# A change to a kernel

A Trainium2 kernel in Tile. Each change is traced through the code before it is run; then its result is given, and at the end why.

## The inputs

The reference program's inputs, by name, type and shape:

~~~text
L0_attn_x: float32 [4, 512, 256]
L0_attn_W_K: float32 [16, 128, 256]
L0_attn_W_Q: float32 [16, 128, 256]
L0_attn_W_V: float32 [16, 128, 256]
L0_attn_W_O: float32 [256, 2048]
L0_ffn_down_w: float32 [256, 128]
L0_ffn_down_b: float32 [128]
L0_ffn_up_w: float32 [128, 256]
L0_ffn_up_b: float32 [256]
L0_ffn_router_w: float32 [256, 8]
L0_ffn_router_b: float32 [8]
L0_ffn_shared_w1: float32 [128, 128]
L0_ffn_shared_b1: float32 [128]
L0_ffn_shared_w2: float32 [128, 128]
L0_ffn_shared_b2: float32 [128]
L0_ffn_core_w: float32 [256, 256]
L0_ffn_core_b: float32 [256]
L0_ffn_e0_w1: float32 [128, 128]
L0_ffn_e0_b1: float32 [128]
L0_ffn_e0_w2: float32 [128, 128]
L0_ffn_e0_b2: float32 [128]
L0_ffn_e1_w1: float32 [128, 256]
L0_ffn_e1_b1: float32 [256]
L0_ffn_e1_w2: float32 [256, 128]
L0_ffn_e1_b2: float32 [128]
L0_ffn_e2_w1: float32 [128, 384]
L0_ffn_e2_b1: float32 [384]
L0_ffn_e2_w2: float32 [384, 128]
L0_ffn_e2_b2: float32 [128]
L0_ffn_e3_w1: float32 [128, 512]
L0_ffn_e3_b1: float32 [512]
L0_ffn_e3_w2: float32 [512, 128]
L0_ffn_e3_b2: float32 [128]
L0_ffn_e4_w1: float32 [128, 128]
L0_ffn_e4_b1: float32 [128]
L0_ffn_e4_w2: float32 [128, 128]
L0_ffn_e4_b2: float32 [128]
L0_ffn_e5_w1: float32 [128, 256]
L0_ffn_e5_b1: float32 [256]
L0_ffn_e5_w2: float32 [256, 128]
L0_ffn_e5_b2: float32 [128]
L0_ffn_e6_w1: float32 [128, 384]
L0_ffn_e6_b1: float32 [384]
L0_ffn_e6_w2: float32 [384, 128]
L0_ffn_e6_b2: float32 [128]
L0_ffn_e7_w1: float32 [128, 512]
L0_ffn_e7_b1: float32 [512]
L0_ffn_e7_w2: float32 [512, 128]
L0_ffn_e7_b2: float32 [128]
L0_c: float32 [4, 256]
L0_wmod: float32 [256, 1536]
~~~

## The kernel

This version passes the check below. Parts that the changes do not touch are left out, as marked.

~~~python
from contextlib import ExitStack
from itertools import chain
import numpy as np
import concourse.bass as bass
import concourse.tile as tile
from concourse import mybir
from concourse.bass import ts
from concourse.masks import make_causal_mask, make_identity
from concourse._compat import with_exitstack
F32 = mybir.dt.float32
F32R = mybir.dt.float32r
I32 = mybir.dt.int32
AF = mybir.ActivationFunctionType
ALU = mybir.AluOpType
AX = mybir.AxisListType
PSUM = bass.MemoryType.PSUM
P = 128
B, S, D = 4, 512, 256
H, DH = 16, 128
NT = S // P
DC = D // P
HG = 4
NG = H // HG
L = 128
HID = (128, 256, 384, 512, 128, 256, 384, 512)
E = len(HID)
NCH = sum(HID) // P
COST_LAMBDA = 1e-07
LN_EPS = 1e-05
SCALE = 1.0 / DH**0.5
MASKED = -1e10
BIG = 3e38
ORDER = (3, 2, 0, 6, 4, 5, 1, 7)
PLACE = tuple(sum(HID[:e]) // P + c for e in ORDER for c in range(HID[e] // P))
def runs(blocks):
    out = []
    for x in blocks:
        if out and x == sum(out[-1]):
            out[-1][1] += 1
        else:
            out.append([x, 1])
    return out
N1, N2 = 0, NCH
UNITS = {
# ... lines 45 to 51 left out
DOWN_AT = (2 * NCH + 8) * P
C_B1, C_B2, C_DOWN = 0, NCH + 1, NCH + 1 + E + 1
C_END = C_DOWN + 1
R_ROUTER, R_COST, R_DESC = 2 * D, 2 * D + E, 2 * D + 2 * E
R_END = R_DESC + E
E_AT = (256, 0, 384, 768)
E_STEP = 384
E_END = 1280
R = 32
NB = P // R
PAIR_AT = (0, 4, 7, 9)
PAIRS = 10
X = PAIRS * R
X_LAST = PAIR_AT[NT - 1] * R
LAG = 3
FFN_LAG = 3
PLACES = 256
WARM = 14
FIRST_UNITS = (
# ... lines 71 to 76 left out
LOAD_AT = {
# ... lines 78 to 83 left out
ZERO_AT = 22
# ... lines 85 to 99 left out
):
    nc = tc.nc
    const = ctx.enter_context(tc.tile_pool(name="const", bufs=1))
    work = ctx.enter_context(tc.tile_pool(name="work", bufs=2))
    small = ctx.enter_context(tc.tile_pool(name="small", bufs=2))
    psum = ctx.enter_context(tc.tile_pool(name="psum", bufs=2, space=PSUM))
    dram = ctx.enter_context(tc.tile_pool(name="dram", bufs=1, space=bass.MemoryType.DRAM))
    def mm3(o, w, m, start: bool, stop: bool):
        (wh, wl), (mh, ml) = w, m
        nc.tensor.matmul(o, lhsT=wl, rhs=mh, start=start, stop=False)
        nc.tensor.matmul(o, lhsT=wh, rhs=ml, start=False, stop=False)
        nc.tensor.matmul(o, lhsT=wh, rhs=mh, start=False, stop=stop)
    def f32(a: bass.AP) -> bass.AP:
        return a.bitcast(F32)
    def rest(eng, lo, full, hi):
        return eng.tensor_tensor(lo, full, f32(hi), ALU.subtract)
    ctx.enter_context(tc.manual_schedule(engines={mybir.EngineType.PE}))
    xs = []
    for b in range(B):
        xs.append(const.tile([P, NT, D], F32, tag=f"x{b}", name=f"x{b}"))
    def load_x(b: int, pieces: int = 1):
        n = NT // pieces
        for i in range(pieces):
            r0 = b * S + i * n * P
            nc.sync.dma_start(
                xs[b][:, i * n : (i + 1) * n, :],
                x[r0 : r0 + n * P, :].rearrange("(t p) d -> p t d", p=P),
            )
    ct = const.tile([P, C_END], F32, tag="cols", name="cols")
    nc.scalar.dma_start(ct, cols)
    b1 = ct[:, C_B1:C_B2]
    cT = const.tile([P, DC, B], F32, tag="cT", name="cT")
# ... lines 132 to 134 left out
    def load_wm(n: int):
        for c in range(DC):
            tag = ("zh", "zl")[c]
            wm[n, c] = work.tile([P, 512], F32, tag=tag, name=f"wmod_{n}_{c}", bufs=3)
            nc.sync.dma_start(wm[n, c], wmod[ts(c, P), ts(n, 512)])
    def load_runs(to: bass.AP, src: list):
        at = 0
        for a in src:
            nc.sync.dma_start(to[:, at : at + a.shape[-1]], a)
            at += a.shape[-1]
    recent_dma: list = [None]
    def stage_unit(src, nm: str):
        st = work.tile([P, 512], F32, tag="stage", name=f"st_{nm}")
        recent_dma[0] = nc.sync.dma_start(st, src).ins
        return st
    def load_unit(src, nm: str, early: bool = False, by=nc.gpsimd):
        return part_unit(stage_unit(src, nm), nm, early, by)
    def part_unit(st, nm: str, early: bool, by=nc.gpsimd):
        u = const.tile([P, 2, 512], F32R, tag="wu", name=nm, bufs=10)
        hi, lo = u[:, 0], u[:, 1]
        if early:
            nc.scalar.copy(hi, st)
        else:
            nc.gpsimd.tensor_scalar(hi, st, 1.0, 1.0, ALU.mult, ALU.mult)
        if by is not None:
            rest(by, lo, st, hi)
        return hi, lo
    def part(u, at: int, n: int):
        return u[0][:, at : at + n], u[1][:, at : at + n]
    later: dict[int, list] = {}
# ... lines 165 to 168 left out
    def load_wf(u: str):
        wf_u[u] = const.tile([P, 8 * P], F32, tag="wu", name=f"wf_{u}", bufs=10)
        load_runs(wf_u[u], [wf[:, at * P : (at + n) * P] for at, n in runs(UNITS[u])])
# ... lines 172 to 181 left out
    def stage_first():
        if first_units:
            nm, i, n, place = first_units.pop(0)
            units, src = {"wqk": (wqk_u, wqk), "wv": (wv_u, wv), "wo": (wo_u, wo)}[nm]
            first_staged.append((n, place, units, i, f"{nm}{i}", stage_unit(src[i], f"{nm}{i}")))
    def part_first(n: int, place: int):
        while first_staged and first_staged[0][:2] == (n, place):
            _, _, units, i, nm, st = first_staged.pop(0)
            units[i] = part_unit(st, nm, True)
            stage_first()
    stage_first()
    rt = const.tile([P, R_END - R_ROUTER], F32, tag="rows", name="rows")
    nc.sync.dma_start(rt, rows[R_ROUTER:].partition_broadcast(P))
    router_w = const.tile([P, DC, E], F32, tag="router", name="router")
# ... lines 196 to 198 left out
    minus_half = const.tile([P, NT], F32, tag="minus_half", name="minus_half")
    nc.gpsimd.memset(minus_half, -0.5)
    ident = const.tile([P, P], F32, tag="ident", name="ident")
    make_identity(nc, ident)
    mask = const.tile([P, NT, P], F32, tag="mask", name="mask")
# ... lines 204 to 210 left out
    def keep_warm(n: int, tag: str):
        pw = psum.tile([P, P], F32, tag=tag, name=f"pw_{tag}", bufs=1)
        for _ in range(n):
            nc.tensor.matmul(pw, lhsT=zeros, rhs=zeros, start=True, stop=True)
    keep_warm(WARM, "av")
    sc_e = small.tile([P, DC, B], F32, bufs=1, tag="silu_e", name="sc_e")
    sc = small.tile([P, DC, B], F32, bufs=1, tag="silu", name="sc")
    def mod_w(c: int, f: int, n: int) -> bass.AP:
        return wm[f // 512, c][:, f % 512 : f % 512 + n]
    modT = const.tile([P, 8, B], F32, tag="modT", name="modT")
    def by_column(pt, f: int, at: int):
        for i in range(4):
            for c in range(DC):
                nc.tensor.matmul(
                    pt[:, at + i, :],
                    lhsT=mod_w(c, f + i % 2 * P + (i // 2) * (D if at == 0 else 3 * D), P),
                    rhs=sc[:, c, :],
                    start=(c == 0),
                    stop=(c == DC - 1),
                )
    def set_modulation(which: int, pt):
        m = modT[:, 4 * which : 4 * which + 4, :]
        nc.vector.tensor_copy(m[:, :2, :], pt[:, :2, :])
        nc.vector.tensor_scalar(m[:, 2:, :], pt[:, 2:4, :], 1.0, None, ALU.add)
    gates_d = dram.tile([B, 2, D], F32, tag="gates", name="gates_d")
    GATES = B * 2 * DC
    def second_modulation():
        pt = psum.tile([P, 8, B], F32, tag="pj", name="pt_mod_1", bufs=3)
# ... lines 239 to 241 left out
        sgn, mag, g = (
            small.tile([P, GATES], F32, bufs=1, tag=f"gate_{k}", name=f"g_{k}") for k in "smg"
# ... lines 244 to 252 left out
    def store_gates():
        pg = psum.tile([GATES, P], F32, tag="pj", name="pg", bufs=3)
        nc.tensor.transpose(pg, gates_at[0], ident)
        rows_g = work.tile([GATES, P], F32, tag="tmp", name="g_rows")
        nc.vector.tensor_copy(rows_g, pg)
        nc.sync.dma_start(gates_d.rearrange("b i (c p) -> (b i c) p", p=P), rows_g)
    def gate_rows(b: int, which: int):
        t = const.tile([P, D], F32, tag=f"gate{b}", name=f"gate_{b}_{which}")
        nc.sync.dma_start(t, gates_d[b, which].partition_broadcast(P))
        return t
    def normed(b: int, which: int):
        st = small.tile([P, NT, 6], F32, tag="st", name=f"st_{b}_{which}")
        mv = small.tile([P, NT, 2], F32, tag="mv", name=f"mv_{b}_{which}")
# ... lines 266 to 271 left out
        rstd = small.tile([P, NT], F32, tag="rstd", name=f"rstd_{b}_{which}")
        on_pool(nc.gpsimd.tensor_scalar, rstd, mv[:, :, 1], LN_EPS, 1.0, ALU.add, ALU.mult)
        on_pool(nc.gpsimd.tensor_tensor, rstd, rstd, minus_half, ALU.pow)
        for _ in range(2 if which else 5):
            yield
        xn = xns[b, which] = work.tile([P, DC, NT, P], F32, tag="xn", name=f"xn_{b}_{which}", bufs=1)
# ... lines 278 to 292 left out
    def modulated(b: int, which: int):
        xn = xns[b, which]
        if which:
            h2[b] = const.tile([P, DC, S], F32, tag=f"hTh{b}", name=f"h2_{b}")
        else:
            hi = const.tile([P, DC, S], F32R, tag=f"hTh{b}", name=f"hTh_{b}")
            lo = const.tile([P, DC, S], F32R, tag=f"hTl{b}", name=f"hTl_{b}")
            hT[b] = hi, lo
        whole = []
        def turn(c: int):
            ptr = psum.tile([P, S], F32, tag="pj", name=f"ptn_{b}_{which}_{c}", bufs=3)
            for t in range(NT):
                nc.tensor.transpose(ptr[:, ts(t, P)], xn[:, c, t, :], ident)
            whole.append(ptr)
        def scaled(c: int):
            ptr = whole[c]
            to = h2[b][:, c, :] if which else ptr
            scale = modT[:, 4 * which + 2 + c, b : b + 1]
            shift = modT[:, 4 * which + c, b : b + 1]
            if c:
                nc.scalar.activation(to, ptr, AF.Identity, bias=shift, scale=scale)
            else:
                nc.vector.tensor_scalar(to, ptr, scale, shift, ALU.mult, ALU.add)
        def parts(c: int):
            nc.scalar.copy(hi[:, c, :], whole[c])
            recent["turned"] = rest(nc.vector, lo[:, c, :], whole[c], hi[:, c, :]).ins
# ... lines 319 to 326 left out
    def all_of(f, *args):
        for _ in f(*args):
            pass
    def norm_batch(b: int, which: int):
        all_of(normed, b, which)
    def gate_attention(b: int):
        gate_a[b] = gate_rows(b, 0)
    def values(b: int, pr: int, u: int):
        hh, hl = hT[b]
        if u == 0:
            vs[b, pr] = (
                work.tile([P, NT - 1, 2 * DH], F32R, tag="vh", name=f"vh_{b}_{pr}", bufs=3),
                work.tile([P, NT - 1, 2 * DH], F32R, tag="vl", name=f"vl_{b}_{pr}", bufs=3),
                work.tile([P, 2 * DH], F32, tag="vf", name=f"vf_{b}_{pr}", bufs=3),
            )
        vh, vl, vf = vs[b, pr]
        pv = psum.tile([P, 2, 2 * DH], F32, tag="pj", name=f"pv_{b}_{pr}_{u}", bufs=3)
# ... lines 344 to 359 left out
    def project(b: int, h: int, w: int):
        hh, hl = hT[b]
        nm = "qk"[w]
        pp = psum.tile([P, S], F32, tag="pj", name=f"p{nm}_{b}_{h}", bufs=3)
# ... lines 364 to 372 left out
    def projected(b: int, h: int, w: int, pp):
        nm = "qk"[w]
        f = 0 if w else P
        first = work.tile([P, P], F32, tag=f"{nm}f", name=f"{nm}f_{b}_{h}")
        hi = work.tile([P, S - f], F32R, tag=f"{nm}h", name=f"{nm}h_{b}_{h}")
        lo = work.tile([P, S - f], F32R, tag=f"{nm}l", name=f"{nm}l_{b}_{h}")
        nc.scalar.copy(first, pp[:, :P])
        nc.scalar.copy(hi, pp[:, f:])
        rest(nc.vector, lo, pp[:, f:], hi)
        return first, hi, lo
    def weights(b: int, h: int, q, k):
        e = work.tile([P, E_END], F32, tag="e", name=f"e_{b}_{h}")
        nm = small.tile([P, NT], F32, tag="nmax", name=f"nmax_{b}_{h}", bufs=4)
        tot = small.tile([P, NT], F32, tag="tot", name=f"tot_{b}_{h}", bufs=4)
        inv = small.tile([P, NT], F32, tag="inv", name=f"inv_{b}_{h}", bufs=4)
        for t in range(NT):
            n = (t + 1) * P
            ps = psum.tile([P, S], F32, tag="sc", name=f"ps_{b}_{h}_{t}")
# ... lines 391 to 413 left out
    def turned(b: int, h: int, e):
        tb = work.tile([P, NB, X], F32, tag="T", name=f"T_{b}_{h}")
# ... lines 416 to 426 left out
        moved = dram.tile([NB, R, NB, X], F32, tag="moved", name=f"moved_{b}_{h}")
# ... lines 428 to 431 left out
        aT = work.tile([P, NB, X], F32, tag="aT", name=f"aT_{b}_{h}", bufs=3)
        recent["moved"] = nc.sync.dma_start(aT, moved.rearrange("i s a x -> (i s) a x")).ins
        return aT
    def parted(b: int, h: int, aT):
        hi = work.tile([P, NB, X_LAST], F32R, tag="aTh", name=f"aTh_{b}_{h}")
        full = aT[:, :, :X_LAST]
        nc.scalar.copy(hi, full)
        lo = full.bitcast(F32R)
        if last_heads:
            rest(nc.vector, lo, full, hi)
        else:
            rest(nc.gpsimd, lo, full, hi)
        return hi, lo, aT[:, :, X_LAST:]
    def mixed(b: int, h: int, aT):
# ... lines 446 to 448 left out
        pz = psum.tile([P, NB, NT, R], F32, tag="av", name=f"pz_{b}_{h}", bufs=1)
# ... lines 450 to 453 left out
        zh = work.tile([P, S], F32R, tag="zh", name=f"zh_{b}_{h}", bufs=3)
        zl = work.tile([P, S], F32R, tag="zl", name=f"zl_{b}_{h}", bufs=3)
# ... lines 456 to 467 left out
    def on_pool(f, *args):
        with ExitStack() as behind:
            for ins in pool_order:
                behind.enter_context(tc.issue_after(ins))
            done_last = f(*args).ins
        if in_order:
            pool_order[:] = [done_last]
    def pair(a: bass.AP) -> bass.AP:
        return a.unsqueeze(1).to_broadcast([P, 2, a.shape[-1]])
    outs: dict[tuple[int, int], list] = {}
    def project_out(b: int, h: int, z):
        g, j = h // HG, h % HG
        if j == 0:
            outs[b, g] = [
                psum.tile([P, 2, D], F32, tag=f"po{u}", name=f"po_{b}_{g}_{u}", bufs=1)
                for u in range(NT // 2)
            ]
        for u, po in enumerate(outs[b, g]):
# ... lines 486 to 494 left out
            if j == HG - 1:
                tmp = work.tile([P, 2, D], F32, tag="tmp", name=f"tmp_{b}_{g}_{u}")
# ... lines 497 to 503 left out
    def per_token(a: bass.AP) -> bass.AP:
        return a.unsqueeze(2).to_broadcast([P, NT, E])
    def per_tile(a: bass.AP, n: int = NT) -> bass.AP:
        return a.unsqueeze(1).to_broadcast([P, n, a.shape[-1]])
    dtok: dict[int, bass.AP] = {}
    logits: dict[int, bass.AP] = {}
    def down(b: int, also: str = ""):
        dtok[b] = work.tile(
# ... lines 512 to 517 left out
        lg = logits[b] = small.tile([P, NT, E], F32, tag="r_lg", name=f"r_lg_{b}{also}", bufs=2)
        for u in range(NT // 2):
            pd = psum.tile([P, 2, L + E], F32, tag="pj", name=f"pd_{b}_{u}{also}", bufs=3)
# ... lines 521 to 533 left out
    def route(b: int):
        def t2(nm):
            return small.tile([P, NT], F32, tag=f"r_{nm}", name=f"r_{nm}_{b}", bufs=2)
        def t3(nm):
            return small.tile([P, NT, E], F32, tag=f"r_{nm}", name=f"r_{nm}_{b}", bufs=2)
        lg, s = logits[b], t3("s")
        m, sm, f, g2 = (t2(nm) for nm in ("m", "sm", "f", "g2"))
        hot = hot2[b] = small.tile([P, 2, NT, E], F32, tag="hot", name=f"hot_{b}", bufs=2)
        g = gates2[b] = small.tile([P, 2, NT], F32, tag="g", name=f"g_{b}", bufs=B)
        g1 = g[:, 0]
        def top(to):
            nc.vector.tensor_reduce(m, lg, AX.X, ALU.max)
            nc.vector.tensor_tensor(lg, lg, per_token(m), ALU.subtract)
            yield
            nc.vector.scalar_tensor_tensor(s, lg, 0.0, per_tile(desc), op0=ALU.is_ge, op1=ALU.mult)
            nc.vector.tensor_reduce(f, s, AX.X, ALU.max)
            yield
            nc.vector.tensor_tensor(to, s, per_token(f), ALU.is_equal)
        def from_tanh(to, spare):
            nc.vector.tensor_scalar(spare, to, -1.0, 1.0, ALU.mult, ALU.add)
            nc.vector.reciprocal(spare, spare)
            yield
            nc.vector.scalar_tensor_tensor(to, to, 1.0, spare, op0=ALU.add, op1=ALU.mult)
# ... lines 557 to 563 left out
        mn = mine[b] = small.tile([P, NT, E], F32, tag="mine", name=f"mine_{b}", bufs=2)
# ... lines 565 to 584 left out
    tri = const.tile([P, P], F32, tag="tri", name="tri")
    one = const.tile([P, 1], F32, tag="one", name="one")
    ones = one.to_broadcast([P, P])
    over = const.tile([P, B], F32, tag="over", name="over")
    table = [dram.tile([E * S, L], F32, tag=f"table{b}", name=f"table{b}") for b in range(B)]
    given = [dram.tile([E * S, L], F32, tag=f"given{b}", name=f"given{b}") for b in range(B)]
    def order_constants():
# ... lines 592 to 602 left out
        pb = psum.tile([P, L], F32, tag="pj", name="pdb", bufs=3)
# ... lines 604 to 611 left out
    HALF = E * PLACES
    ZERO_ROWS = 6
# ... lines 614 to 627 left out
    def turn_hidden(b: int, to, also: str = ""):
        pt = psum.tile([P, S], F32, tag="pj", name=f"ptk_{b}{also}", bufs=3)
        for t in range(NT):
            nc.tensor.transpose(pt[:, ts(t, P)], dtok[b][:, t, :], ident)
        dF[b] = to
        nc.scalar.copy(to, pt)
    HIDDEN_TAG = ("vh", "vl")
    def hidden_tile(b: int):
        return work.tile([P, S], F32, tag=HIDDEN_TAG[b % 2], name=f"dF_{b}", bufs=3)
    def place(b: int):
        pp = psum.tile([P, NT, E], F32, tag="pj", name=f"pp_{b}", bufs=3)
# ... lines 639 to 649 left out
        pos = small.tile([P, NT, E], F32, tag="r_half", name=f"pos_{b}", bufs=2)
# ... lines 651 to 656 left out
        at = hot2[b]
        nc.vector.tensor_tensor(at, at, pos.unsqueeze(1).to_broadcast([P, 2, NT, E]), ALU.mult)
        yield
        at_sum = small.tile([P, 2, NT], F32, tag="at_sum", name=f"at_sum_{b}", bufs=2)
        nc.vector.tensor_reduce(at_sum, at, AX.X, ALU.add)
        places[b] = small.tile([P, 2 * NT], I32, tag="places", name=f"places_{b}", bufs=B)
        nc.vector.tensor_copy(places[b], at_sum.rearrange("p k t -> p (k t)"))
        most = small.tile([P, E], F32, tag="most", name=f"most_{b}", bufs=2)
# ... lines 665 to 668 left out
    def bring(b: int):
        brought: list = []
        for t in range(NT):
            if t and not in_order:
                yield
            for k in range(2):
# ... lines 675 to 692 left out
    def w1(i: int):
        return wf_u["first0" if i < 8 else "first1" if i < 16 else "mixed"][:, ts(i % 8, P)]
    def w2(i: int):
        u, at = ("second0", i) if i < 8 else ("second1", i - 8) if i < 16 else ("mixed", i - 12)
        return wf_u[u][:, ts(at, P)]
    cvec = const.tile([P, 1], F32, tag="cvec", name="cvec")
    CHUNKS = [(e, c, HID[e] // P) for e in ORDER for c in range(HID[e] // P)]
    rest_state: dict[str, bass.AP] = {}
    def constant():
        gb = rest_state["gb"] = small.tile([P, NCH], F32, tag="gb", name="gb", bufs=1)
        nc.scalar.activation(gb, b1[:, :NCH], AF.Gelu)
        total = rest_state["b2"] = small.tile([P, 1], F32, tag="b2s", name="b2s", bufs=1)
        nc.vector.tensor_reduce(total, ct[:, C_B2 : C_B2 + E], AX.X, ALU.add)
        nc.vector.scalar_tensor_tensor(
            total, ct[:, C_B2 + E : C_B2 + E + 1], 0.1, total, op0=ALU.mult, op1=ALU.add
        )
        w = wf_u["core"][:, 7 * P :]
        nc.vector.tensor_scalar(w, w, 0.1, None, ALU.mult)
    def idle_rows(half: int):
        if half == 0:
            rest_state["idle"] = work.tile([P, E, L], F32, tag="e", name="idle")
        pi = psum.tile([P, E // 2, L], F32, tag="pj", name=f"pi_{half}", bufs=3)
# ... lines 715 to 726 left out
    def idle_sum():
        row = work.tile([P, L], F32, tag="tmp", name="idle_row")
        nc.vector.tensor_reduce(
            row, rest_state["idle"].rearrange("p e l -> p l e"), AX.X, ALU.add
        )
        rest_state["row"] = row
    def idle_column():
        row = rest_state["row"]
        pc = psum.tile([P, 1], F32, tag="pj", name="pc", bufs=3)
        nc.tensor.matmul(pc, lhsT=row, rhs=ident[:, :1], start=True, stop=True)
        nc.vector.tensor_tensor(cvec, rest_state["b2"], pc, ALU.add)
    def output_bias():
        out_b = work.tile([P, 2, D], F32, tag="tmp", name="out_b")
        nc.sync.dma_start(
            out_b.rearrange("p k d -> p (k d)"), rows[:R_ROUTER].partition_broadcast(P)
        )
        obias = const.tile([P, D], F32, tag="mask", name="obias")
        nc.vector.tensor_tensor(obias, out_b[:, 0, :], out_b[:, 1, :], ALU.add)
        return obias
    class Experts:
        def __init__(self, b: int, first: int = 0):
            self.b, self.at = b, first
            self.nm = f"s{b}_{first}" if first else f"s{b}"
            self.got = {}
            self.ready = {}
        def rows(self, t: bass.AP, i: int):
            at = self.at * E + 2 * i * PLACES
            return t[at : at + 2 * PLACES, :]
        def get(self, i: int):
            tag = "stage" if self.b == 0 and i < 2 else "kh"
            got = self.got[i] = work.tile([P, 2 * PLACES], F32, tag=tag, name=f"got_{self.nm}_{i}")
            assert self.b in at_rows
            rows_t = self.rows(table[self.b], i)
            for a in range(NB):
                nc.sync.dma_start(
                    got[a * R : (a + 1) * R].rearrange("r (j l) -> r j l", l=R),
                    rows_t[:, a * R : (a + 1) * R].rearrange("(j r) l -> r j l", r=R),
                )
        def turn(self, i: int, by_gelu: bool = True):
            full = self.ready[i] = work.tile(
                [P, 2 * PLACES], F32, tag="kl", name=f"full_{self.nm}_{i}"
            )
            nc.vector.transpose(full, self.got[i])
            if self.b == 0 and by_gelu:
                nc.scalar.activation(full, full, AF.Gelu)
        def second(self, k: int, hid, acc):
            e, c, n = CHUNKS[k]
            i, half = divmod(ORDER.index(e), 2)
            tiles = PLACES // P
            for t in range(tiles):
                nc.tensor.matmul(
                    acc[:, half * PLACES + t * L :][:, :L],
                    lhsT=hid[:, ts(t, P)],
                    rhs=w2(k),
                    start=half == 0 and c == 0 and t == 0,
                    stop=half == 1 and c == n - 1 and t == tiles - 1,
                )
            if half == 0 or c < n - 1:
                return
            y = work.tile([P, 2, tiles, L], F32, tag="stage", name=f"y_{self.nm}_{i}")
            nc.vector.tensor_tensor(
                y,
                acc.rearrange("p (h t l) -> p h t l", h=2, l=L),
                rest_state["idle"][:, 2 * i : 2 * i + 2, :]
                .unsqueeze(2)
                .to_broadcast([P, 2, tiles, L]),
                ALU.subtract,
            )
            nc.sync.dma_start(
                self.rows(given[self.b], i).rearrange("(t p) l -> p t l", p=P),
                y.rearrange("p h t l -> p (h t) l"),
            )
    class Chunks:
        def __init__(self):
            self.at = 0
            self.accs = 0
            self.going = []
        def first(self, m, k: int, narrow: bool = False):
            e, c, n = CHUNKS[k]
            i, half = divmod(ORDER.index(e), 2)
            third = self.at % 3 == 2 and not narrow
            ph = psum.tile(
                [P, S],
# ... lines 810 to 814 left out
            nc.tensor.matmul(
                ph,
                lhsT=w1(k),
                rhs=m.ready[i][:, half * PLACES : (half + 1) * PLACES],
                start=True,
                stop=True,
            )
            hid = work.tile([P, PLACES], F32, tag=("qh", "ql")[self.at % 2], name=f"hid_{m.nm}_{k}")
# ... lines 823 to 825 left out
        def second(self):
            m, k, hid = self.going.pop(0)
            e, c, n = CHUNKS[k]
            if c == 0 and ORDER.index(e) % 2 == 0:
                tag = "pj" if self.accs == 0 else ACC[self.accs % 2]
                self.acc = psum.tile(
                    [P, S], F32, tag=tag, name=f"acc_{m.nm}_{e}", bufs=3 if tag == "pj" else 1
                )
                self.accs += 1
            m.second(k, hid, self.acc)
    ACC = ("po0", "po1")
    experts = [Experts(b) for b in range(B)]
    shared_act: dict[int, bass.AP] = {}
    def shared(b: int, also: str = ""):
        ph = psum.tile([P, S], F32, tag="pj", name=f"ph_shared_{b}{also}", bufs=3)
        nc.tensor.matmul(ph, lhsT=wf_u["core"][:, 6 * P : 7 * P], rhs=dF[b], start=True, stop=True)
        act = shared_act[b] = work.tile(
            [P, S], F32, tag="zl", name=f"act_shared_{b}{also}", bufs=3
        )
        nc.scalar.activation(act, ph, AF.Gelu, bias=b1[:, NCH:])
    def hidden_gelu(b: int):
        nc.scalar.activation(dF[b], dF[b], AF.Gelu)
    taken: dict[int, bass.AP] = {}
    def take(b: int, also: str = ""):
        y = taken[b] = work.tile([P, 2, NT, L], F32, tag="aT", name=f"taken_{b}{also}", bufs=3)
        for t in range(NT):
            for k in range(2):
                on_pool(
                    nc.gpsimd.indirect_dma_start,
                    y[:, k, t, :],
                    None,
                    given[b][:, :],
                    bass.IndirectOffsetOnAxis(ap=places[b][:, k * NT + t : k * NT + t + 1], axis=0),
                )
            yield
    def gated(b: int):
        y, g = taken[b], gates2[b]
        for t in range(NT):
            nc.scalar.activation(y[:, 0, t, :], y[:, 0, t, :], AF.Copy, scale=g[:, 0, t : t + 1])
            nc.vector.scalar_tensor_tensor(
                y[:, 0, t, :],
                y[:, 1, t, :],
                g[:, 1, t : t + 1],
                y[:, 0, t, :],
                op0=ALU.mult,
                op1=ALU.add,
            )
            yield
    sums: dict[int, bass.AP] = {}
    def combine(b: int, tiles=range(NT), also: str = ""):
        n = len(tiles) * P
        at = tiles[0] * P
        tag, bufs = ("sc", 2) if b else ("pj", 3)
        po = psum.tile([P, S], F32, tag=tag, name=f"po_sum_{b}_{at}{also}", bufs=bufs)[:, :n]
        nc.tensor.matmul(
            po,
            lhsT=wf_u["core"][:, 7 * P :],
            rhs=shared_act[b][:, at : at + n],
            start=True,
            stop=False,
        )
        for i, t in enumerate(tiles):
            nc.tensor.matmul(
                po[:, ts(i, P)],
                lhsT=taken[b][:, 0, t, :],
                rhs=ident,
                start=False,
                stop=i == len(tiles) - 1,
            )
        if at == 0:
            sums[b] = work.tile([P, S], F32, tag="T", name=f"sum_{b}{also}")
        nc.scalar.activation(sums[b][:, at : at + n], po, AF.Identity, bias=cvec)
    gx: dict[int, bass.AP] = {}
    def core_inputs(b: int):
        gx[b] = const.tile([P, DC, S], F32, tag=f"hTl{b}", name=f"gx_{b}")
        for c in range(DC):
            nc.scalar.activation(gx[b][:, c, :], h2[b][:, c, :], AF.Gelu)
            yield
    gate_b: dict[int, bass.AP] = {}
    def load_gate(b: int):
        gate_b[b] = gate_rows(b, 1)
    def gate_bias(b: int):
        gbias = work.tile([P, D], F32, tag="vf", name=f"gbias_{b}", bufs=3)
        on_pool(nc.gpsimd.tensor_tensor, gbias, rest_state["obias"], gate_b[b], ALU.mult)
        yield
        for u in range(NT // 2):
            xu = xs[b][:, 2 * u : 2 * u + 2, :]
            on_pool(nc.gpsimd.tensor_tensor, xu, xu, pair(gbias), ALU.add)
            yield
    pys: dict[tuple[int, int], bass.AP] = {}
    def core(b: int, u: int, also: str = ""):
        py = pys[b, u] = psum.tile([P, 2, D], F32, tag="pj", name=f"py_{b}_{u}{also}", bufs=3)
        for t in range(2):
            for c in range(DC):
                nc.tensor.matmul(
                    py[:, t, :],
                    lhsT=gx[b][:, c, ts(2 * u + t, P)],
                    rhs=wf_u["core"][:, c * D : (c + 1) * D],
                    start=c == 0 and t == 0,
                    stop=False,
                )
    def up(b: int, u: int, last: bool = False, also: str = ""):
        py = pys[b, u]
        y = work.tile([P, 2, D], F32, tag="tmp", name=f"y_{b}_{u}{also}")
        xu = xs[b][:, 2 * u : 2 * u + 2, :]
        r0 = b * S + 2 * u * P
        for t in range(2):
            nc.tensor.matmul(
                py[:, t, :],
                lhsT=sums[b][:, ts(2 * u + t, P)],
                rhs=wf_u["core"][:, 4 * P : 6 * P],
                start=False,
                stop=t == 1,
            )
        if not last:
            nc.vector.tensor_tensor(y, py, pair(gate_b[b]), ALU.mult)
            if also or b == 0:
                on_pool(nc.gpsimd.tensor_tensor, y, y, xu, ALU.add)
            else:
                nc.vector.tensor_tensor(y, y, xu, ALU.add)
            stores.append((out[r0 : r0 + 2 * P, :].rearrange("(t p) d -> p t d", p=P), y))
            return
        for t in range(2):
            nc.vector.tensor_tensor(y[:, t, :], py[:, t, :], gate_b[b], ALU.mult)
            nc.vector.tensor_tensor(y[:, t, :], y[:, t, :], xu[:, t, :], ALU.add)
            nc.sync.dma_start(out[r0 + t * P : r0 + (t + 1) * P, :], y[:, t, :])
    stores: list = []
    def store():
        for to, y in stores:
            nc.sync.dma_start(to, y)
        stores.clear()
    def second_norm(b: int):
        yield from normed(b, 1)
        yield
        yield from modulated(b, 1)
        yield
        yield
        yield from tokens(b)
    def tokens(b: int):
        yield from down(b)
        yield from to_experts(b)
        for _ in range(4):
            yield
        yield from to_rows(b)
    routing: dict = {}
    def to_experts(b: int):
        routing[b] = route(b)
        for at in routing[b]:
            if at == "mine":
                return
            yield
    def to_rows(b: int):
        nc.scalar.activation(dtok[b], dtok[b], AF.Gelu)
        moves = chain(place(b), bring(b))
        while next(moves, "end") != "end" or next(routing[b], "end") != "end":
            yield
    def turned_late(b: int):
        turn_hidden(b, hidden_tile(b))
    def all_ffn():
        row = Chunks()
        running: list = []
        def begin(g, every: int = 1):
            running.append((g, every, at))
        def later_do(f, *args):
            def g():
                f(*args)
                yield
            return g()
        at = 0
        PLAN: dict[int, list] = {}
        def plan(n: int, f, *args):
            PLAN.setdefault(n, []).append((f, args))
        plan(2, lambda: begin(second_norm(2)))
        plan(2, lambda: begin(to_rows(1)))
        plan(1, idle_rows, 0)
        plan(8, idle_rows, 1)
        plan(10, idle_sum)
        plan(16, idle_column)
        plan(56, lambda: missing.append(load_flag()))
        plan(6, lambda: rest_state.update(obias=output_bias()))
        for b, n in ((0, 9), (1, 20), (2, 38), (3, 50)):
            if b == 0:
                plan(n - 3, hidden_gelu, b)
            else:
                plan(n - 6, turned_late, b)
            plan(n, shared, b)
        plan(18, lambda: begin(second_norm(3)))
        for b, n in ((0, 15), (1, 26), (2, 42), (3, 54)):
            plan(n, lambda b=b: begin(core_inputs(b), 3))
        for b, n in ((0, 14), (1, 14), (2, 47), (3, 62)):
            plan(n - 4, load_gate, b)
            plan(n, lambda b=b: begin(gate_bias(b), 2))
        for b, n in ((0, 29), (1, 49), (2, 69)):
            plan(n, lambda b=b: begin(take(b), 2))
            plan(n + 10, lambda b=b: begin(gated(b)))
            if b < 1:
                plan(n + 12, core, b, 0)
                plan(n + 13, core, b, 1)
                plan(n + 15, combine, b)
                plan(n + 17, up, b, 0)
                plan(n + 18, up, b, 1)
                plan(n + 25, store)
        groups = [(m, i) for m in experts for i in range(E // 2)]
        firsts = []
        for g, (m, i) in enumerate(groups):
            k0 = next(k for k, (e, _, _) in enumerate(CHUNKS) if ORDER.index(e) == 2 * i)
            firsts.append(m.b * NCH + k0)
        turns = [max(n - 4, firsts[g - 1] if g else 0) for g, n in enumerate(firsts)]
        for g, (m, i) in enumerate(groups):
            if g >= 2:
                plan(max(firsts[g] - 9, turns[g - 2] + 1), m.get, i)
            if g >= 1:
                plan(turns[g], m.turn, i)
        for m in experts:
            for k in range(NCH):
                row.first(m, k, at < 10)
                if len(row.going) > FFN_LAG:
                    row.second()
                for f, args in PLAN.pop(at, ()):
                    f(*args)
                for r in list(running):
                    g, every, since = r
                    if (at - since) % every == 0 and next(g, r) is r:
                        running.remove(r)
                at += 1
# ... lines 1051 to 1053 left out
        for g, *_ in running:
            all_of(lambda g=g: g)
        all_of(take, 3)
        core(1, 0)
        core(1, 1)
        combine(1)
        combine(2)
        for b in (1, 2):
            if b == 2:
                core(b, 0)
                core(b, 1)
            up(b, 0)
            up(b, 1)
            store()
        core(3, 0)
        core(3, 1)
        weighed = gated(3)
        next(weighed)
        next(weighed)
        combine(3, range(2))
        up(3, 0, True)
        next(weighed)
        next(weighed)
        combine(3, range(2, NT))
        up(3, 1, True)
        yield
    missing: list = []
    def load_flag():
        flags = small.tile([P, 1], F32, tag="flags", name="flags", bufs=1)
        flag = small.tile([P, 1], I32, tag="flag", name="flag", bufs=1)
        nc.vector.tensor_reduce(flags, over, AX.X, ALU.max)
        nc.vector.tensor_scalar(flags, flags, float(PLACES), 1.0, ALU.is_gt, ALU.mult)
        nc.vector.tensor_copy(flag, flags)
        return nc.values_load(flag[P - 1 :, :1], min_val=0, max_val=1)
    def left_over():
        zeros = work.tile([P, 3, L], F32, tag="tmp", name="zeros")
        nc.vector.memset(zeros, 0.0)
        for b in range(B):
            for at in range(0, HALF // P, ZERO_ROWS):
                clear(table[b], at, 1, zeros)
            all_of(down, b, "_all")
            nc.scalar.activation(dtok[b], dtok[b], AF.Gelu)
            all_of(bring, b)
            turn_hidden(b, work.tile([P, S], F32, tag="vh", name=f"dF_{b}_all", bufs=3), "_all")
            shared(b, "_all")
            row = Chunks()
            row.accs = 1
            m = Experts(b, PLACES)
            for k in range(NCH):
                i, half = divmod(ORDER.index(CHUNKS[k][0]), 2)
                if i not in m.ready:
                    m.get(i)
                    m.turn(i, False)
                row.first(m, k)
                row.second()
            all_of(take, b, "_all")
            all_of(gated, b)
            for u in range(NT // 2):
                core(b, u, "_all")
            combine(b, also="_all")
            for u in range(NT // 2):
                up(b, u, also="_all")
            store()
    def start():
        nc.scalar.activation(sc_e, cT, AF.Exp, scale=-1.0)
        x0 = xs[0]
        st = small.tile([P, NT, 6], F32, tag="st", name="st_0_0")
        mv = small.tile([P, NT, 2], F32, tag="mv", name="mv_0_0")
        rstd = small.tile([P, NT], F32, tag="rstd", name="rstd_0_0")
        for two in (slice(0, 2), slice(2, NT)):
            for t in range(two.start, two.stop):
                nc.vector.bn_stats(st[:, t, :], x0[:, t, :])
            for t in range(two.start, two.stop):
                nc.vector.bn_aggr(mv[:, t, :], st[:, t, :])
            nc.gpsimd.tensor_scalar(rstd[:, two], mv[:, two, 1], LN_EPS, 1.0, ALU.add, ALU.mult)
            nc.gpsimd.tensor_tensor(rstd[:, two], rstd[:, two], minus_half[:, two], ALU.pow)
        nc.vector.tensor_scalar(sc_e, sc_e, 1.0, None, ALU.add)
        nc.vector.reciprocal(sc_e, sc_e)
        nc.vector.tensor_mul(sc, cT, sc_e)
        pt = psum.tile([P, 4, B], F32, tag="po1", name="pt_mod_0", bufs=1)
        by_column(pt, 0, 0)
        wqk_u[0] = part_unit(st_qk, "wqk0", True, None)
        xn = work.tile([P, NT, D], F32, tag="xn", name="xn_0_0", bufs=1)
        def norm(t: int):
            return nc.vector.tensor_scalar(
                xn[:, t, :], x0[:, t, :], mv[:, t, 0:1], rstd[:, t : t + 1], ALU.subtract, ALU.mult
            )
        norm(0)
        norm(1)
        shift = small.tile([P, 1], F32, tag="shift", name="shift_0_0", bufs=1)
        nc.vector.scalar_tensor_tensor(
            shift, mv[:, 3, 0:1], -1.0, rstd[:, 3:], op0=ALU.mult, op1=ALU.mult
        )
        last = norm(2)
# ... lines 1148 to 1150 left out
        with tc.issue_after(last.ins):
            wv_u[0] = part_unit(st_v, "wv0", False)
        hh, hl = hT[0] = tuple(
            const.tile([P, DC, S], F32R, tag=f"hT{k}0", name=f"hT{k}_0_0") for k in "hl"
        )
        ptr = [psum.tile([P, S], F32, tag="pj", name=f"ptn_0_0_{c}", bufs=3) for c in range(DC)]
# ... lines 1157 to 1160 left out
        for c in range(DC):
            scale, shift = modT[:, 2 + c, 0:1], modT[:, c, 0:1]
            nc.scalar.activation(hh[:, c, :], ptr[c], AF.Identity, bias=shift, scale=scale)
            full = psum.tile([P, S], F32, tag="sc", name=f"full_0_0_{c}")
            nc.vector.tensor_scalar(full, ptr[c], scale, shift, ALU.mult, ALU.add)
            recent["norm"] = rest(nc.vector, hl[:, c, :], full, hh[:, c, :]).ins
        wqk_u[1] = part_unit(st_qk1, "wqk1", True)
        pps = [
            psum.tile([P, S], F32, tag=tag, name=f"p{nm}_0_0", bufs=bufs)
            for nm, tag, bufs in (("q", "pj", 3), ("k", "po0", 1))
        ]
        wh, wl = wqk_u[0]
        for c in range(DC):
            for w, pp in enumerate(pps):
                at = slice((DC * w + c) * DH, (DC * w + c + 1) * DH)
                nc.tensor.matmul(pp, lhsT=wl[:, at], rhs=hh[:, c, :], start=c == 0, stop=False)
                nc.tensor.matmul(pp, lhsT=wh[:, at], rhs=hh[:, c, :], start=False, stop=False)
        for c in range(DC):
            for w, pp in enumerate(pps):
                at = slice((DC * w + c) * DH, (DC * w + c + 1) * DH)
                nc.tensor.matmul(
                    pp, lhsT=wh[:, at], rhs=hl[:, c, :], start=False, stop=c == DC - 1
                )
        return [projected(0, 0, w, pp) for w, pp in enumerate(pps)]
# ... lines 1185 to 1190 left out
    N = len(order)
    waiting = []
    done = []
    begun_norms = []
    def modulate(b: int, which: int):
        m = modulated(b, which)
        next(m)
        begun_norms.append(m)
    def end_norm():
        for m in begun_norms:
            next(m)
        begun_norms.clear()
# ... lines 1203 to 1215 left out
    def down_and_route(b: int):
        all_of(down, b)
        if b == 0:
            all_of(to_experts, b)
            all_of(lambda: routing[b])
    def place_early(b: int):
        all_of(place, b)
        sending[b] = bring(b)
        next(sending[b])
    sending: dict = {}
    def send_more(b: int):
        next(sending[b])
        if b not in dF:
            turned_late(b)
    def send_rest(b: int):
        all_of(lambda: sending[b])
    def part_one(k: int):
        b, h, aT = waiting[k]
        waiting[k] = b, h, parted(b, h, aT)
    ctx.enter_context(tc.issue_after(recent["norm"]))
    dr = const.tile([P, DC, L + E], F32, tag="dr", name="dr")
    dbias = const.tile([P, L], F32, tag="dbias", name="dbias")
    rbias = const.tile([P, E], F32, tag="rbias", name="rbias")
    first_place = const.tile([P, E], F32, tag="first_place", name="first_place")
    desc = const.tile([P, E], F32, tag="desc", name="desc")
    def router_parts():
        with tc.issue_after(recent["moved"]):
            for c in range(DC):
                nc.sync.dma_start(dr[:, c, :L], wf[:, DOWN_AT + c * L : DOWN_AT + (c + 1) * L])
        rt3 = rt.rearrange("p (k e) -> p k e", e=E)
        biases = small.tile([P, 2, E], F32, tag="biases", name="biases", bufs=1)
        for i, e in enumerate(ORDER):
            nc.vector.tensor_copy(dr[:, :, L + i : L + i + 1], router_w[:, :, e : e + 1])
            nc.vector.tensor_copy(biases[:, :, i : i + 1], rt3[:, :2, e : e + 1])
            nc.vector.tensor_copy(desc[:, i : i + 1], rt3[:, 2, e : e + 1])
            nc.gpsimd.memset(first_place[:, i : i + 1], float(i * PLACES))
        nc.vector.tensor_tensor(rbias, biases[:, 0], biases[:, 1], ALU.subtract)
# ... lines 1253 to 1265 left out
    def units_of(n: int) -> list:
        if n >= N:
            return []
        b, h = order[n]
        out = []
        if b == B - 1 and h + HG < H:
            out.append(("wqk", h + HG))
            if h % 2 == 0:
                out.append(("wv", (h + HG) // 2))
        if b == 0 and h >= HG and h % 2 == 0:
            out.append(("wo", h // 2))
        return out
    def beside_head(n: int, b: int, h: int, least, exp, by_sum):
# ... lines 1279 to 1284 left out
        with ExitStack() as behind:
            for i in (least, exp, by_sum) if n <= 2 * HG else ():
                behind.enter_context(tc.issue_after(i))
            part_first(n, 0)
            for f, *args in later.pop(n, ()):
                f(*args)
    for n, (b, h) in enumerate(order):
# ... lines 1292 to 1295 left out
        beside_head(n, b, h, *second)
        if nb is not None:
            q = project(nb, nh, 0)
        next(scores)
        if nb is not None:
            k = project(nb, nh, 1)
        end_norm()
        e, _, exp, by_sum = next(scores)
# ... lines 1304 to 1306 left out
        if h % 2 == 0:
            values(b, h // 2, 1)
        elif nb is not None:
            values(nb, nh // 2, 0)
        if n == N - 2:
            last_heads.append(True)
        if done:
            finish(n, *done.pop())
        if len(waiting) == LAG:
            db, dh, aT = waiting.pop(0)
            done.append((db, dh, mixed(db, dh, aT)))
        with ExitStack() as after:
            if n < HG * (B - 1) and h == 2:
                after.enter_context(tc.issue_after(recent["turned"]))
            waiting.append((b, h, turned(b, h, e)))
        with tc.issue_after(by_sum), tc.issue_after(exp):
            for units, i, nm, st in staged_units:
                units[i] = part_unit(st, nm, True)
        if n == N - 1:
            experts[0].get(0)
# ... lines 1327 to 1344 left out
    )
    in_order.append(True)
    with tc.issue_after(recent["z"]), tc.issue_after(recent["zl"]):
        experts[0].turn(0)
# ... lines 1349 to 1352 left out
    n = N
    going = True
    while going:
        if done:
            finish(n, *done.pop())
        end_norm()
        if waiting:
            db, dh, aT = waiting.pop(0)
            done.append((db, dh, mixed(db, dh, aT)))
        for i in range(3 if n - N <= 2 else 5):
            going = next(steps, True) is None
# ... lines 1364 to 1370 left out
def kernel(**inputs):
# ... lines 1372 to 1374 left out
    def chunked(w):
        return w.reshape(-1, P, w.shape[1]).transpose(1, 0, 2).reshape(P, -1)
    def heads(w):
        return w.reshape(H, DH, DC, P).transpose(0, 3, 2, 1)
# ... lines 1379 to 1424 left out
    for name, v in packed.items():
        v = np.ascontiguousarray(v)
        arrays[f"in_{name}"] = v
        args.append(
            nc.dram_tensor(
# ... lines 1430 to 1432 left out
    args.append(nc.dram_tensor("out_0", (B * S, D), F32, kind="ExternalOutput").ap())
# ... lines 1434 to 1438 left out
~~~

## The check

Each version is built for the chip and then run in the instruction-level simulator with its race detector on. The run must end, and the outputs must be finite and agree with the reference within bounds. A version can fail by a data race, a semaphore race, a deadlock, NaN or inf, wrong values, a read of memory that it has not written, or a refusal by the build. The simulator fills memory that was never written with NaN and refuses most reads of bytes that still belong to an earlier tile. Tile gives a tile its slot at its first write; tiles of one tag take their slots in the order in which the code first writes them, while other ready work may be reordered; a deadlock over slots is found when the kernel is built.

## Change 1, to the kernel above

~~~diff
--- before.py
+++ after.py
@@ -913,7 +913,7 @@
             on_pool(nc.gpsimd.tensor_tensor, xu, xu, pair(gbias), ALU.add)
             yield
     pys: dict[tuple[int, int], bass.AP] = {}
-    def core(b: int, u: int, also: str = ""):
+    def core(b: int, u: int, also: str = "", done: bool = False):
         py = pys[b, u] = psum.tile([P, 2, D], F32, tag="pj", name=f"py_{b}_{u}{also}", bufs=3)
         for t in range(2):
             for c in range(DC):
@@ -922,9 +922,19 @@
                     lhsT=gx[b][:, c, ts(2 * u + t, P)],
                     rhs=wf_u["core"][:, c * D : (c + 1) * D],
                     start=c == 0 and t == 0,
-                    stop=False,
+                    stop=done and c == DC - 1 and t == 1,
                 )
+    def core_part(b: int, u: int):
+        core(b, u, done=True)
+        py = pys.pop((b, u))
+        part = work.tile([P, 2, D], F32, tag="tmp", name=f"part_{b}_{u}")
+        xu = xs[b][:, 2 * u : 2 * u + 2, :]
+        nc.vector.tensor_tensor(part, py, pair(gate_b[b]), ALU.mult)
+        nc.vector.tensor_tensor(xu, xu, part, ALU.add)
     def up(b: int, u: int, last: bool = False, also: str = ""):
+        alone = (b, u) not in pys
+        if alone:
+            pys[b, u] = psum.tile([P, 2, D], F32, tag="pj", name=f"pu_{b}_{u}{also}", bufs=3)
         py = pys[b, u]
         y = work.tile([P, 2, D], F32, tag="tmp", name=f"y_{b}_{u}{also}")
         xu = xs[b][:, 2 * u : 2 * u + 2, :]
@@ -934,7 +944,7 @@
                 py[:, t, :],
                 lhsT=sums[b][:, ts(2 * u + t, P)],
                 rhs=wf_u["core"][:, 4 * P : 6 * P],
-                start=False,
+                start=alone and t == 0,
                 stop=t == 1,
             )
         if not last:
@@ -1010,7 +1020,7 @@
                 plan(n - 6, turned_late, b)
             plan(n, shared, b)
         plan(18, lambda: begin(second_norm(3)))
-        for b, n in ((0, 15), (1, 26), (2, 42), (3, 54)):
+        for b, n in ((0, 15), (1, 22), (2, 42), (3, 54)):
             plan(n, lambda b=b: begin(core_inputs(b), 3))
         for b, n in ((0, 14), (1, 14), (2, 47), (3, 62)):
             plan(n - 4, load_gate, b)
@@ -1019,12 +1029,13 @@
             plan(n, lambda b=b: begin(take(b), 2))
             plan(n + 10, lambda b=b: begin(gated(b)))
             if b < 1:
-                plan(n + 12, core, b, 0)
-                plan(n + 13, core, b, 1)
                 plan(n + 15, combine, b)
                 plan(n + 17, up, b, 0)
                 plan(n + 18, up, b, 1)
                 plan(n + 25, store)
+        for b, n in ((0, 28), (1, 34), (2, 58)):
+            plan(n, core_part, b, 0)
+            plan(n + 3, core_part, b, 1)
         groups = [(m, i) for m in experts for i in range(E // 2)]
         firsts = []
         for g, (m, i) in enumerate(groups):
@@ -1054,14 +1065,9 @@
         for g, *_ in running:
             all_of(lambda g=g: g)
         all_of(take, 3)
-        core(1, 0)
-        core(1, 1)
         combine(1)
         combine(2)
         for b in (1, 2):
-            if b == 2:
-                core(b, 0)
-                core(b, 1)
             up(b, 0)
             up(b, 1)
             store()
@@ -1108,8 +1114,9 @@
                 row.second()
             all_of(take, b, "_all")
             all_of(gated, b)
-            for u in range(NT // 2):
-                core(b, u, "_all")
+            if b == B - 1:
+                for u in range(NT // 2):
+                    core(b, u, "_all")
             combine(b, also="_all")
             for u in range(NT // 2):
                 up(b, u, also="_all")
~~~

### Trace

1. The diff, hunk by hunk.
- `core` gains `done`. The last matmul's `stop` becomes `done and c == DC - 1 and t == 1`. It touches the PSUM tag "pj", `bufs=3`.
- New `core_part` calls `core(b, u, done=True)`, pops `pys[b, u]`, writes `part` (tag "tmp"), reads `gate_b[b]`, and adds into `xs[b]`.
- `up` gains `alone`. When `(b, u)` is absent from `pys` it makes tile `pu_{b}_{u}` on "pj" and stores it in `pys`.
- The first matmul of `up` gets `start=alone and t == 0`.
- `core_inputs(1)` starts at 22, formerly 26.
- `core` for batch 0 leaves the plan. `core_part` comes in at 28/31, 34/37 and 58/61.
- The tail of `all_ffn` loses `core` for batches 1 and 2.
- `left_over` calls `core` only for `b == B - 1`.

2. Arithmetic. The old result was (core + sums·W)·gate + x. The new one puts core·gate into x, and `up` gives (sums·W)·gate + xu. The sum is the same up to rounding. Batch 3 is not planned through `core_part`. It calls `core(3, 0)` and `core(3, 1)` with `done` False, so `stop` is False there, and `up(3, 0, True)` finds the key in `pys`: `alone` False, `start=False`. That path is unchanged.

3. Are the inputs of `core_part` written before it? For batch 1, `begin(core_inputs(1), 3)` runs at 22. The running loop follows in the same iteration, so (22-22)%3 == 0 gives c=0 at 22, c=1 at 25, and the end at 28. `core_part(1, 0)` is at 34. Batch 0: 15 and 18, used at 28. Batch 2: 42 and 45, used at 58. `load_gate` runs at 10, 10 and 43. Every name exists in `gx` and `gate_b` before use, and Tile draws the dependencies from the accesses. This suspicion closes on `plan(n, lambda b=b: begin(core_inputs(b), 3))` and `plan(n - 4, load_gate, b)`.

4. Does starting `gx[1]` earlier break the slot of tag `hTl1`? The earlier tile there is `lo` of `hT[1]`, read by the attention projections. These precede `all_ffn` stepping by many instructions, and `h2[1]` sits in the other tag, `hTh1`. The lines that start the second norm of batch 1 are partly left out. `to_rows(1)` at 2 shows that `down(1)` and the routing start of batch 1 lie before it, so `h2[1]` has been traced. No fault is found.

5. Does the in-place update of `xs[b]` collide with `gate_bias`? `gate_bias` adds on GpSimd into the same `xu`, and `core_part` adds on VectorE with `nc.vector.tensor_tensor(xu, xu, part, ALU.add)`. Batch 0's bias is begun at 14 and ends by 18; batch 2's steps at 47, 49 and 51, before 58. Both are tracked tile accesses, and addition commutes. The operands are legal: `tensor_tensor(part, py, pair(gate_b[b]))` has one PSUM input and one SBUF input, within the Trainium skill's PSUM rule that a VectorE instruction takes at most one tensor from PSUM. `pair` gives [128, 2, 256], as in `up`.

6. Tag "tmp" with 2 buffers. `part` tiles live only inside `core_part`, at 28, 31, 34, 37, 58 and 61. `y_0_0` and `y_0_1` are written at 46 and 47 and stored at 54 by `plan(n + 25, store)`. No `part` falls between 46 and 54. `idle_row` (10 to 16) has no tmp writer in between. No cycle arises here.

7. PSUM flags. In `core`, `start` is set once per bank (c=0, t=0), and t=1 overwrites because its bits were cleared: tile [128, 2, 256] fp32 is exactly 2 KiB, one bank. `up` alone does the same: t=0 with `start=True`, t=1 with False, into clear bits. Within the main pass this gives right values.

8. The life of entries in `pys`. `core_part` does `py = pys.pop((b, u))`. `up` does `alone = (b, u) not in pys`, then `pys[b, u] = psum.tile(...)`, and nothing pops that entry. Trips in the main pass:
- at 46, `up(0, 0)`: key absent, `pu_0_0` stored.
- at 47, `up(0, 1)`: `pu_0_1` stored.
- tail: `up(1, 0)`, `up(1, 1)`, `up(2, 0)`, `up(2, 1)` store four more.
At the end `pys` holds six stale entries for batches 0 to 2.

9. What does `left_over` do with them? Before, `core(b, u, "_all")` replaced `pys[b, u]` with a new tile. Now that call stands under `if b == B - 1:`. For b=0, `up(0, 0, also="_all")` finds the key, so `alone` is False. No tile `pu_0_0_all` is made, `py` is the main pass's `pu_0_0`, and its first matmul has `start=False`. So `left_over` writes and then reads the old PSUM tile, adding onto the old product. The call of `left_over` lies in unprinted lines, but `missing.append(load_flag())` makes the flag for it, and a runtime condition still needs the body traced at build.

10. What does that do to slots? A tile's release depends on all its accessors, so each `pu_b_u` keeps its "pj" slot until its last access, now in `left_over`. Tag "pj" has `bufs=3`. Slot count in code order:
- after 47: `pu_0_0` and `pu_0_1` hold two slots, leaving one for all later "pj" tiles (`ph_shared_2`, `py_1_*`, `py_2_*` and others). Those can pass one by one only if each is free before the next first write.
- tail: `up(1, 0)` takes the third slot with `pu_1_0` and keeps it.
- `up(1, 1)` needs a slot for `pu_1_1`. All three are held until `up(0, 0, "_all")`, `up(0, 1, "_all")` and `up(1, 0, "_all")`.
Those come after `pu_1_1`. PE is under `manual_schedule`, so its matmuls keep code order, and tiles of one tag are first written in code order. Can a release come earlier? Only with no later accessor, and `up` in `left_over` reads `py` by `nc.vector.tensor_tensor(y, py, pair(gate_b[b]), ALU.mult)`. The wait is closed on itself.

11. Correction to step 9's emphasis: the stale accumulation would be a wrong value only if `left_over` ran, and slot allocation for the whole kernel comes first. The simulator is not reached.

12. Weighing. The main-pass arithmetic, sources and tmp slots hold. The fault is the undropped `pys` entry, which stretches six one-bank tiles of a three-slot tag into `left_over`. The allocation for `pu_1_1`, at the latest, has no slot that can become free. This is certain on every schedule, given that `left_over` is traced, and it ranks above the possible wrong sums. The forecast is a deadlock over slots, found at build.

Verdict before the run: it deadlocks (chance of passing: 5 in 100).

### Result

The version deadlocked.

~~~text
DeadlockException: Deadlock detected!
Tile pu_1_1_9941 (needed by I-9943, InstMatmult from kernel.py::943) is waiting for a slot of tag 'pj' of pool 'psum' (bufs=3); all of that tag's slots are held by pu_0_0_9485, pu_0_1_9499, pu_1_0_9935.
If the tiles on a line above must be live at the same time, raise bufs= for their tag or give some of them another tag.
  line 1441, in kernel: with tile.TileContext(nc, schedule_with_timeline_sim=True) as tc:
~~~

## Trying a fix

Steps 8 and 10 found it: the message's holders pu_0_0, pu_0_1 and pu_1_0 fill the three slots of 'pj', so pu_1_1 waits. A repair must drop each entry of `pys` when `up` takes it, which also gives `left_over` fresh tiles.

~~~diff
--- before.py
+++ after.py
@@ -936,5 +936,5 @@
         if alone:
             pys[b, u] = psum.tile([P, 2, D], F32, tag="pj", name=f"pu_{b}_{u}{also}", bufs=3)
-        py = pys[b, u]
+        py = pys.pop((b, u))
         y = work.tile([P, 2, D], F32, tag="tmp", name=f"y_{b}_{u}{also}")
         xu = xs[b][:, 2 * u : 2 * u + 2, :]
~~~

Each PSUM tile of `up` now ends at its VectorE reads, so `pu_1_1` can reuse a slot. In `left_over`, batches 0 to 2 find no key and start their own bank, while batch 3 calls `core` first and keeps its partial sum. The remaining risk is a hidden fault in the earlier `gx[1]` or in the two slots of "tmp"; that risk looks small. Chance of passing: 87 in 100.

The patched version passed the check.

The pass confirms that dropping the entry lets the build finish and that the main pass's values agree; it does not show that `left_over` ran, and the patched version was not run on a chip. The patch cures the fault for the check: it adds no ordering and gives up no part of the change. Emptying `pys` before the loop of `left_over` would also mend it, so the words "must drop each entry of `pys` when `up` takes it" are too strong.

## Why change 1 failed

The rule that decides the case is that tiles of one tag share `bufs` slots, and a tile keeps its slot until its last accessor. The first half shows in the message, and the late accessors come from the code of `left_over`. Before the change, `core(b, u, "_all")` replaced every entry of `pys` before `up` read it, so no PSUM tile that the main pass had left in `pys` was used there.

On a chip. The build stops while the instructions are being ordered, so no program exists and nothing reaches a chip.

The trace in hindsight. The forecast before the run was right: step 8 found the entries that nothing pops, and step 10 counted the held slots.

Step 10 is false where it lists `ph_shared_2` and `py_1_*` among the "pj" tiles that come after 47: `shared(2)` is planned at 38 and `core_part(1, ...)` at 34 and 37, so of its named tiles only `py_2_*`, at 58 and 61, come later. The count of held slots does not rest on that list.

The call of `left_over` is left out, as step 9 says; the message settles that its uses were traced. Step 4 also rested on left-out lines. By the code, the patched version also removes the stale sum of step 9, since each `up` of batches 0 to 2 in `left_over` starts a fresh tile. Its pass bears out steps 3 to 6 for the check.

To carry over. When a change makes a tile only if a dictionary lacks its key, check that the key is dropped or its entry replaced before a later pass uses it, and follow the dictionary into passes such as `left_over`: an entry left there can hold a slot of a small tag until that pass.
